# A change to a kernel

A Trainium2 kernel in Tile. Each change is traced through the code before it is run; then its result is given, and at the end why.

## The kernel

This version passes the check below. Parts that the changes do not touch are left out, as marked.

~~~python
import heapq
import math
from contextlib import ExitStack
import concourse.bass as bass
import concourse.tile as tile
from concourse import mybir
from concourse.masks import make_identity
from concourse._compat import with_exitstack
F32 = mybir.dt.float32
BF16 = mybir.dt.bfloat16
AF = mybir.ActivationFunctionType
ALU = mybir.AluOpType
AX = mybir.AxisListType
PSUM = bass.MemoryType.PSUM
P = 128
D = 256
NH = 16
HD = 16
BLK = 16
FF = 704
HF = FF // 2
FB = FF // BLK
HC = [i * 128 for i in range(5)] + [FF - 128]
LN_EPS = 1e-5
UP = 2.0**22
FLOOR = 2.0**22 + 2.0
BELOW = 1.0 - 2.0**-21
def blocks(ap, n=BLK):
    return ap.rearrange("p (g e) -> p g e", e=n)
# ... lines 30 to 39 stand in the diff
    def __init__(self):
        self.ops = []
        self.pools = {}
        self.last = {}
        self.readers = {}
    def pool(self, name, tiles):
# ... lines 46 to 51 stand in the diff
        for t in reads:
            if t in self.last:
                after.add(self.last[t])
        for t in writes:
            after.update(self.readers.get(t, ()))
            if t in self.last:
                after.add(self.last[t])
        for t in reads:
            self.readers.setdefault(t, []).append(i)
        for t in writes:
            self.last[t] = i
            self.readers[t] = []
        bufs = list(dict.fromkeys(t[0] for t in (*reads, *writes) if isinstance(t[0], Buf)))
        for b in bufs:
            b.users += 1
        self.ops.append(
            dict(engine=engine, us=us, rank=rank, fn=fn, bufs=bufs, port=port, table=table,
                 land=land, then=[], left=len(after), at=0.0)
        )
        for a in sorted(after):
            self.ops[a]["then"].append(i)
    def order(self):
# ... lines 74 to 79 left out
        table = None
# ... lines 81 to 87 left out
        pools = {k: list(v) for k, v in self.pools.items()}
        while left:
            moved = False
            for e, ready in waiting.items():
# ... lines 92 to 184 left out
):
    nc = tc.nc
    S, NB, _ = x.shape
    NJ = NB // P
    GT = S * P
    KC = D // P
    NV = D + 2 * NH
    wp = ctx.enter_context(tc.tile_pool(name="w", bufs=1))
    fp = ctx.enter_context(tc.tile_pool(name="f", bufs=1))
    ps = ctx.enter_context(tc.tile_pool(name="ps", bufs=1, space=PSUM))
    def one(shape, name, pool=wp, dtype=F32):
        return pool.tile(shape, dtype, tag=name, name=name)
    banks = [one([P, 512], f"bank{i}", ps) for i in range(8)]
    xs_of = [one([P, S, D], f"x{i}", fp) for i in range(8)]
    ident = one([P, P], "ident")
    make_identity(nc, ident)
    ident16 = one([P, P], "ident16", dtype=BF16)
# ... lines 202 to 215 stand in the diff
    wvz = one([P, KC, 2 * D], "wvz")
    bvz = one([P, 2 * D], "bvz")
    wqkB = one([P, KC, 2 * D], "wqkB")
    wvgB = one([P, KC, NV], "wvgB")
    woB = one([P, KC, D], "woB")
    bqkB = one([P, 2 * D], "bqkB")
# ... lines 222 to 233 stand in the diff
        nc.vector.scalar_tensor_tensor(
            xs, more, 1.0, xs, ALU.mult, ALU.add, accum_out=norms[key][0][:, s : s + 1]
        )
    def take_var(key, xs, s):
        sums, var = norms[key][:2]
        nc.scalar.activation(
            dev,
            xs,
            AF.Square,
            scale=-float(D),
# ... lines 244 to 257 stand in the diff
    def normalize(dst, xs, key, s):
        _, _, rstd, off = norms[key][:4]
# ... lines 260 to 275 stand in the diff
    def over_scales(a, src, rs):
# ... lines 277 to 477 stand in the diff
        made = [one(shape, f"{name}{i}", pool, dtype) for i in range(n)]
        plan.pool(name, made)
        return made
    plan.pool("mm", banks[:4])
    plan.pool("bank", banks[4:])
    plan.pool("x", xs_of)
    tiles("turned", 6, [P, KC, GT], fp)
    floored = tiles("xn", 2, [P, S * D // BLK, BLK + 1], fp)
    floored += tiles("h", 2, [P, FB, BLK + 1], fp)
    tiles("qax", 2, [P, S * D], fp)
    tiles("qmx", 1, [P, S * D], fp, BF16)
    tiles("sx", 3, [P, 3, S * D // BLK], fp)
    tiles("sil", 2, [P, HF], fp)
    tiles("qa", 4, [P, FF], fp)
    tiles("qm", 2, [P, FF], fp, BF16)
    tiles("sh", 5, [P, 3, FB], fp)
    tiles("hqT", 3, [P, 6, P], fp)
    tiles("tok", 1, [P, S, D], fp)
    tiles("vz", 1, [P, S, 2 * D], bp)
    tiles("e", 1, [P, S, D], bp)
    tiles("st", 2, [P, 2, S * NH], bp)
    tiles("qk", 1, [P, S, 2 * D], bp)
    tiles("vg", 2, [P, S, NV], bp)
    tiles("pp", 3, [P, S, D], bp)
    tiles("sc", 2, [P, S, S * NH], bp)
# ... lines 503 to 519 stand in the diff
                bank = plan.buf("bank")
                def pe(c=c, bank=bank):
                    for s in range(S):
                        nc.tensor.transpose(
                            bank.ap[:, s * P : (s + 1) * P],
                            view()[:, s, c * P : (c + 1) * P],
                            ident,
                        )
                def act(c=c, bank=bank):
                    nc.scalar.copy(dst.ap[:, c, :], bank.ap)
                op("PE", 0.55, at + 0.5 * c, pe, [(src, s) for s in parts], [(bank, 0)])
                op("ACT", 0.6, at + 1 + 0.5 * c, act, [(bank, 0)], [(dst, c)])
            return dst
# ... lines 533 to 559 left out
        def quantize(at, src, parts, a, m, q, us):
# ... lines 561 to 587 left out
            op(
# ... lines 589 to 594 left out
                port=True,
            )
            op(
# ... lines 598 to 605 left out
                port=True,
            )
        def blocks_of(b):
            return lambda: b.ap[:, :, :BLK]
        def attention_a(at):
            xT = turn(at, X, range(S), lambda: X.ap)
            key = ("f1", j)
            vz, e, st = plan.buf("vz"), plan.buf("e"), plan.buf("st")
            for s in range(S):
                bank = plan.buf("bank")
                op(
                    "PE",
# ... lines 618 to 624 stand in the diff
                    nc.vector.scalar_tensor_tensor(
                        vz.ap[:, s, :],
                        bank.ap,
                        norms["a", j][2][:, s : s + 1],
                        bvz,
# ... lines 630 to 639 stand in the diff
                    e.ap.rearrange("p i (n m) -> p (i n) m", m=HD),
                    AX.X,
                    ALU.add,
                )
                nc.vector.reciprocal(st.ap[:, 1, :], st.ap[:, 0, :])
                nc.vector.tensor_mul(st.ap[:, 1, :], st.ap[:, 1, :], st.ap[:, 0, :])
            op("DVE", 1.9, at + 14, ratio, [(e, 0)], [(st, 0)])
            def weigh():
                nc.gpsimd.tensor_mul(
                    e.ap.rearrange("p i (n m) -> p i n m", m=HD),
                    vz.ap[:, :, :D].rearrange("p i (n m) -> p i n m", m=HD),
                    over_blocks(st.ap[:, 1, :]).rearrange("p (i n) m -> p i n m", i=S),
                )
            op(
# ... lines 654 to 659 left out
                port=True,
            )
            for s in range(S):
                op(
# ... lines 664 to 669 left out
                    port=True,
# ... lines 671 to 700 left out
        def ffn_tile(at, k, s, xqT):
            h, qa, qm, sh = (plan.buf(p) for p in ("h", "qa", "qm", "sh"))
            for half in range(2):
                cols = slice(half * HF, (half + 1) * HF)
                g, u, sil = plan.buf("mm"), plan.buf("mm"), plan.buf("sil")
                def hidden(g=g, u=u, cols=cols):
                    for bank, w in ((g, wgT), (u, wuT)):
                        for c in range(KC):
                            nc.tensor.matmul(
                                bank.ap[:, :HF],
                                xqT.ap[:, c, s * P : (s + 1) * P],
                                w[:, c, cols],
                                start=(c == 0),
                                stop=(c == KC - 1),
                            )
                op(
                    "PE",
# ... lines 718 to 724 stand in the diff
                    "ACT",
                    0.46,
                    at + 2.5 + 2.4 * half,
                    lambda g=g, sil=sil: nc.scalar.activation(
                        sil.ap, g.ap[:, :HF], AF.Silu
# ... lines 730 to 732 left out
                    table="silu",
# ... lines 734 to 756 left out
            for i0, i1 in ((0, 4), (4, 6)):
                bank = plan.buf("bank")
# ... lines 759 to 767 left out
                op(
# ... lines 769 to 775 left out
                    [(bank, 0)],
                    [(hqT, i0)],
                )
            o = plan.buf("bank")
            def down():
                for i in range(6):
                    rows = slice(P // 2 if i == 5 else 0, P)
                    nc.tensor.matmul(
                        o.ap[:, :D],
                        hqT.ap[rows, i, :],
                        wdT[rows, i, :],
# ... lines 787 to 793 stand in the diff
                    "DVE",
                    0.5,
                    at + 22,
                    lambda: add_and_sum(key, xs(s), o.ap[:, :D], s),
                    [(o, 0)],
                    [(X, s), (key, "sum", s)],
                )
                variance(at + 23, key, s)
            else:
                op(
                    "DVE",
# ... lines 805 to 810 left out
                op(
# ... lines 812 to 815 left out
                    [(X, s)],
                    (),
                    land=4.0,
                )
        def attention_b(at):
            key = ("b", j)
            root(at, key)
            xT = turn(at, X, range(S), lambda: X.ap)
            def bias():
# ... lines 825 to 845 stand in the diff
                        "DVE",
                        ds,
                        at + 5 + 3 * s,
                        lambda bank=bank, n=n, bvec=bvec, dst=dst, s=s, rstd=rstd: (
                            nc.vector.scalar_tensor_tensor(
                                dst.ap[:, s, :],
                                bank.ap[:, :n],
                                rstd,
                                bvec,
                                ALU.mult,
# ... lines 856 to 862 stand in the diff
                pr = plan.buf("pp")
                def pairs(s=s, pr=pr):
                    nc.vector.tensor_mul(
                        pr.ap,
                        qk.ap[:, s : s + 1, :D].to_broadcast([P, S, D]),
                        qk.ap[:, :, D:],
                    )
                def score(s=s, pr=pr):
                    nc.vector.tensor_reduce(
                        sc.ap[:, s, :],
                        pr.ap.rearrange("p s (n e) -> p (s n) e", e=HD),
# ... lines 874 to 876 left out
                op(
# ... lines 878 to 883 left out
                    port=True,
# ... lines 885 to 924 left out
            def weigh():
                scs = sc.ap.rearrange("p s (t n) -> p s t n", n=NH)
                f = fac.ap[:, 1, :].rearrange("p (s f) -> p s f", s=S)
                shape = [P, S, S, NH]
                nc.gpsimd.tensor_mul(
                    scs, scs, f[:, :, :NH].unsqueeze(2).to_broadcast(shape)
                )
                nc.gpsimd.tensor_mul(
                    scs, scs, f[:, :, NH:].unsqueeze(1).to_broadcast(shape)
                )
# ... lines 935 to 944 left out
            for s in range(S):
# ... lines 946 to 952 left out
                op(
# ... lines 954 to 959 left out
                    port=True,
                )
                def mix(s=s, pv=pv):
                    half = S // 2
                    nc.vector.tensor_add(pv.ap[:, :half], pv.ap[:, :half], pv.ap[:, half:])
                    nc.vector.tensor_add(ob.ap[:, s, :], pv.ap[:, 0, :], pv.ap[:, 1, :])
                op("DVE", 1.15, at + 33 + 3 * s, mix, (), [(pv, 0), (ob, s)], port=True)
            oT = turn(at + 44, ob, range(S), lambda: ob.ap)
            key2 = ("f2", j)
            for s in range(S):
                o = plan.buf("bank")
                op(
                    "PE",
# ... lines 973 to 979 stand in the diff
                    "DVE",
                    0.5,
                    at + 47 + s,
                    lambda s=s, o=o: add_and_sum(key2, xs(s), o.ap[:, :D], s),
                    [(o, 0)],
                    [(X, s), (key2, "sum", s)],
# ... lines 986 to 988 left out
        xqT = ffn_in(24.0, 1)
# ... lines 990 to 992 left out
        xqT = ffn_in(194.0, 2)
# ... lines 994 to 997 left out
    order = plan.order()
# ... lines 999 to 1039 left out
        key = f"in_{i}_{name}_dram"
# ... lines 1041 to 1044 left out
    shape = _np.shape(inputs["L0_attn_a_x"])
# ... lines 1046 to 1050 left out
~~~

## The check

Each version is built for the chip and then run in the instruction-level simulator with its race detector on. The run must end, and the outputs must be finite and agree with the reference within bounds. A version can fail by a data race, a semaphore race, a deadlock, NaN or inf, wrong values, a read of memory that it has not written, or a refusal by the build. The simulator fills memory that was never written with NaN and refuses most reads of bytes that still belong to an earlier tile. Tile gives a tile its slot at its first write; tiles of one tag take their slots in the order in which the code first writes them, while other ready work may be reordered; a deadlock over slots is found when the kernel is built.

## Change 1, to the kernel above

~~~diff
--- before.py
+++ after.py
@@ -30,10 +30,10 @@
 def over_blocks(ap, n=BLK):
     return ap.unsqueeze(2).to_broadcast([ap.shape[0], ap.shape[1], n])
 class Buf:
-    def __init__(self, pool):
+    def __init__(self, pool, ap=None):
         self.pool = pool
         self.users = 0
-        self.ap = None
+        self.ap = ap
 class Plan:
     SYNC = 0.12
     LAND = {"SP": 2.2}
@@ -46,6 +46,8 @@
         self.pools[name] = list(tiles)
     def buf(self, pool):
         return Buf(pool)
+    def given(self, pool, i):
+        return Buf(pool, self.pools[pool].pop(i))
     def op(self, engine, us, rank, fn, reads=(), writes=(), port=False, table=None, land=0.0):
         i = len(self.ops)
         after = set()
@@ -202,14 +204,10 @@
     nc.vector.tensor_copy(ident16, ident)
     ones = one([P, P], "ones")
     nc.gpsimd.memset(ones, 1.0)
-    nhalf = one([P, S], "nhalf")
+    nhalf = one([P, 2, S], "nhalf")
     nc.gpsimd.memset(nhalf, -0.5)
     def load_x(dst, j):
         nc.sync.dma_start(dst, x[:, j * P : (j + 1) * P, :].rearrange("s p d -> p s d"))
-    def load_wT(dst, src):
-        nc.scalar.dma_start(dst, src.rearrange("(c p) n -> p c n", p=P))
-    def load_row(dst, src):
-        nc.scalar.dma_start(dst, src.unsqueeze(0).to_broadcast([P, src.shape[0]]))
     wgT = one([P, KC, FF], "wgT")
     wuT = one([P, KC, FF], "wuT")
     wdT = one([P, 6, D], "wdT")
@@ -222,12 +220,13 @@
     bvgB = one([P, NV], "bvgB")
     boB = one([P, D], "boB")
     lb = one([P, 1], "lb")
+    norm_tiles = {k: one([P, NJ, 6, S], f"norms_{k}") for k in ("a", "f1", "b", "f2")}
+    moments = one([P, NJ, S, 2], "moments")
+    half_moments = one([P, 6], "half_moments")
     norms = {
-        (k, j): t
-        for i, k in enumerate(("a", "f1", "b", "f2"))
-        for t4 in [one([P, NJ, 6, S], f"norms_{k}")]
+        (k, j): [t[:, j, n, :] for n in range(6)]
+        for k, t in norm_tiles.items()
         for j in range(NJ)
-        for t in [[t4[:, j, n, :] for n in range(6)]]
     }
     dev = one([P, D], "dev")
     def add_and_sum(key, xs, more, s):
@@ -244,14 +243,16 @@
             bias=sums[:, s : s + 1],
             accum_out=var[:, s : s + 1],
         )
-    def take_rstd(key):
-        sums, var, y, off, v, t = norms[key]
-        nc.gpsimd.tensor_scalar(v, var, 1.0 / D**3, LN_EPS, ALU.mult, ALU.add)
-        nc.gpsimd.tensor_tensor(y, v, nhalf, ALU.pow)
+    def root_of(v, y, t, half):
+        nc.gpsimd.tensor_tensor(y, v, half, ALU.pow)
         nc.gpsimd.tensor_mul(t, y, y)
         nc.gpsimd.tensor_mul(t, t, v)
         nc.gpsimd.tensor_scalar(t, t, -0.5, 1.5, ALU.mult, ALU.add)
         nc.gpsimd.tensor_mul(y, y, t)
+    def take_rstd(key):
+        sums, var, y, off, v, t = norms[key]
+        nc.gpsimd.tensor_scalar(v, var, 1.0 / D**3, LN_EPS, ALU.mult, ALU.add)
+        root_of(v, y, t, nhalf[:, 0, :])
         if key[0] != "b":
             nc.gpsimd.tensor_mul(off, sums, y)
             nc.gpsimd.tensor_scalar(off, off, -1.0 / D, 0.0, ALU.mult, ALU.add)
@@ -260,16 +261,6 @@
         nc.scalar.activation(
             dst, xs, AF.Identity, scale=rstd[:, s : s + 1], bias=off[:, s : s + 1]
         )
-    def center(w, n, name):
-        mm = banks[0]
-        for c in range(KC):
-            nc.tensor.matmul(
-                mm[:, :n], ones, w[:, c, :], start=(c == 0), stop=(c == KC - 1)
-            )
-        for c in range(KC):
-            nc.vector.scalar_tensor_tensor(
-                w[:, c, :], mm[:, :n], -1.0 / D, w[:, c, :], ALU.mult, ALU.add
-            )
     def to_scales(src, amax, rs):
         nc.vector.tensor_reduce(amax, src, AX.X, ALU.max, apply_absolute_value=True)
         nc.vector.reciprocal(rs, amax)
@@ -277,201 +268,11 @@
         nc.vector.scalar_tensor_tensor(
             blocks(a), over_blocks(rs), -6.0 * BELOW, src, ALU.mult, ALU.mult
         )
-    def to_blocks(src, amax, sc, rs, a):
-        nc.vector.tensor_reduce(
-            amax, blocks(src), AX.X, ALU.max, apply_absolute_value=True
-        )
-        nc.vector.tensor_scalar(sc, amax, 1.0 / 6.0, 1e-12, ALU.mult, ALU.max)
-        nc.vector.reciprocal(rs, sc)
-        nc.vector.scalar_tensor_tensor(
-            blocks(a), blocks(src), -BELOW, over_blocks(rs), ALU.mult, ALU.mult
-        )
     def to_steps(m, a):
         nc.scalar.activation(m, a, AF.Abs, scale=UP)
     def to_grid(dst, a, m):
         nc.vector.scalar_tensor_tensor(a, m, FLOOR, a, ALU.max, ALU.add)
         nc.vector.scalar_tensor_tensor(dst, m, FLOOR, a, ALU.max, ALU.subtract)
-    def prepare_ffn(pool):
-        R = FF // 8
-        def quantize(dst, src, p, n, name):
-            g = n // BLK
-            amax, sc, rs = (
-                pool.tile([P, FF // BLK], F32, tag=t, name=t + name, bufs=2)[:p, :g]
-                for t in ("wamax", "wsc", "wrs")
-            )
-            a = pool.tile([P, FF], F32, tag="wa", name="wa" + name, bufs=2)[:p, :n]
-            m = pool.tile([P, FF], BF16, tag="wm", name="wm" + name, bufs=2)[:p, :n]
-            to_blocks(src, amax, sc, rs, a)
-            to_steps(m, a)
-            to_grid(a, a, m)
-            nc.gpsimd.tensor_mul(blocks(dst), blocks(a), over_blocks(sc))
-        for w, wT, name in ((w_gate, wgT, "g"), (w_up, wuT, "u")):
-            for i in range(4):
-                raw = pool.tile([P, FF], F32, tag="wraw", name=f"w{name}{i}")[:R, : 2 * D]
-                nc.gpsimd.dma_start(
-                    raw.rearrange("p (t k) -> p t k", t=2),
-                    w[2 * R * i : 2 * R * (i + 1), :].rearrange("(t p) k -> p t k", p=R),
-                )
-                wq = pool.tile([P, FF], F32, tag="wq", name=f"wq{name}{i}")[:R, : 2 * D]
-                quantize(wq, raw, R, 2 * D, f"{name}{i}")
-                tp = banks[4 + i % 2]
-                for c in range(KC):
-                    for t in range(2):
-                        nc.tensor.transpose(
-                            tp[:, (2 * c + t) * R : (2 * c + t + 1) * R],
-                            wq[:, t * D + c * P : t * D + (c + 1) * P],
-                            ident[:R, :R],
-                        )
-                nc.scalar.copy(
-                    wT[:, :, 2 * R * i : 2 * R * (i + 1)],
-                    tp[:, : 4 * R].rearrange("p (c n) -> p c n", c=2),
-                )
-        for i in range(2):
-            raw = pool.tile([P, FF], F32, tag="wraw", name=f"wd{i}")
-            nc.gpsimd.dma_start(raw, w_down[i * P : (i + 1) * P, :])
-            wq = pool.tile([P, FF], F32, tag="wq", name=f"wqd{i}")
-            quantize(wq, raw, P, FF, f"d{i}")
-            for h in range(2):
-                tp = banks[4 + h]
-                for c in range(3):
-                    at = HC[3 * h + c]
-                    nc.tensor.transpose(
-                        tp[:, c * P : (c + 1) * P], wq[:, at : at + P], ident
-                    )
-                nc.scalar.copy(
-                    wdT[:, 3 * h : 3 * h + 3, i * P : (i + 1) * P],
-                    tp[:, : 3 * P].rearrange("p (c n) -> p c n", c=3),
-                )
-    def attention_a_sums():
-        with tc.tile_pool(name="a1", bufs=1) as ap1:
-            wqkA = one([P, KC, 2 * D], "wqkA", ap1)
-            load_wT(wqkA[:, :, :D], a_wqT)
-            load_wT(wqkA[:, :, D:], a_wkT)
-            bcol = one([P, 4], "bcol", ap1)
-            nc.scalar.dma_start(bcol[:, 0:2], a_bq.rearrange("(c p) -> p c", p=P))
-            nc.scalar.dma_start(bcol[:, 2:4], a_bk.rearrange("(c p) -> p c", p=P))
-            wnat = one([P, 2, KC, D], "wnat", ap1)
-            load_wT(wnat[:, 0], a_wq)
-            load_wT(wnat[:, 1], a_wk)
-            mapT = one([P, KC, P], "mapT", ap1)
-            nc.gpsimd.memset(mapT, 0.0)
-            for h in range(NH):
-                o = (h % 8) * HD
-                nc.gpsimd.dma_start(mapT[o : o + HD, h // 8, o : o + HD], a_mapT[h])
-            load_wT(wvz[:, :, :D], a_wvT)
-            load_row(bvz[:, :D], a_bv)
-            load_wT(wqkB[:, :, :D], b_wqT)
-            load_wT(wqkB[:, :, D:], b_wkT)
-            load_wT(wvgB[:, :, :D], b_wvT)
-            load_wT(wvgB[:, :, D : D + NH], b_wrT)
-            load_wT(wvgB[:, :, D + NH :], b_wwT)
-            load_wT(woB, b_woT)
-            load_row(bqkB[:, :D], b_bq)
-            load_row(bqkB[:, D:], b_bk)
-            load_row(bvgB[:, :D], b_bv)
-            load_row(bvgB[:, D : D + NH], b_br)
-            load_row(bvgB[:, D + NH :], b_bw)
-            load_row(boB, b_bo)
-            grow = one([P, 2 * D], "grow", ap1)
-            load_row(grow[:, :D], a_bq)
-            load_row(grow[:, D:], a_bk)
-            xna = [one([P, S, D + 1], f"xna{i}", ap1) for i in range(2)]
-            for t in xna:
-                nc.gpsimd.memset(t[:, :, D:], 1.0)
-            gram = banks[6:8]
-            for j in range(NJ):
-                key = ("a", j)
-                xj = xs_of[j % 8]
-                load_x(xj, j)
-                for s in range(S):
-                    nc.vector.tensor_reduce(
-                        norms[key][0][:, s : s + 1], xj[:, s, :], AX.X, ALU.add
-                    )
-                    take_var(key, xj[:, s, :], s)
-                take_rstd(key)
-                xn = xna[j % 2]
-                for s in range(S):
-                    normalize(xn[:, s, :D], xj[:, s, :], key, s)
-                for s in range(S):
-                    edge = dict(start=(j + s == 0), stop=(j == NJ - 1 and s == S - 1))
-                    for c in range(KC):
-                        nc.tensor.matmul(
-                            gram[c][:, : D + 1 - c * P],
-                            xn[:, s, c * P : (c + 1) * P],
-                            xn[:, s, c * P :],
-                            **edge,
-                        )
-            prepare_ffn(ap1)
-            g00 = one([P, P], "g00", ap1)
-            nc.vector.tensor_copy(g00, gram[0][:, :P])
-            g01 = one([P, P], "g01", ap1)
-            nc.vector.tensor_scalar_mul(g01, gram[0][:, P:D], 2.0)
-            g11 = one([P, P], "g11", ap1)
-            nc.vector.tensor_copy(g11, gram[1][:, :P])
-            sums = one([P, KC], "sums", ap1)
-            nc.vector.tensor_scalar_mul(sums[:, 0:1], gram[0][:, D : D + 1], 2.0)
-            nc.vector.tensor_scalar_mul(sums[:, 1:2], gram[1][:, P : P + 1], 2.0)
-            prod = one([P, KC, 2 * D], "prod", ap1)
-            for c in range(KC):
-                mm = banks[c]
-                if c == 0:
-                    nc.tensor.matmul(mm, g00, wqkA[:, 0, :], start=True, stop=True)
-                else:
-                    nc.tensor.matmul(mm, g01, wqkA[:, 0, :], start=True, stop=False)
-                    nc.tensor.matmul(mm, g11, wqkA[:, 1, :], start=False, stop=True)
-                nc.vector.scalar_tensor_tensor(
-                    prod[:, c, :], grow, sums[:, c : c + 1], mm, ALU.mult, ALU.add
-                )
-            nc.vector.tensor_mul(prod, prod, wqkA)
-            part = one([P, 2], "part", ap1)
-            nc.vector.tensor_reduce(
-                part, prod.rearrange("p c (t m) -> p t c m", t=2), AX.XY, ALU.add
-            )
-            tot = banks[2]
-            nc.tensor.matmul(tot[:, 0:2], ones, part, start=True, stop=True)
-            nc.vector.tensor_mul(grow, grow, grow)
-            ssq = one([P, 2], "ssq", ap1)
-            nc.vector.tensor_reduce(
-                ssq, grow.rearrange("p (t m) -> p t m", t=2), AX.X, ALU.add
-            )
-            nc.vector.scalar_tensor_tensor(
-                ssq, ssq, float(NJ * S * P), tot[:, 0:2], ALU.mult, ALU.add
-            )
-            rn = one([P, 2], "rn", ap1)
-            nc.scalar.activation(rn, ssq, AF.Sqrt)
-            nc.vector.reciprocal(rn, rn)
-            nc.vector.tensor_mul(ssq, ssq, rn)
-            nc.vector.tensor_mul(ssq, ssq, rn)
-            nc.vector.tensor_reduce(lb, ssq, AX.X, ALU.add)
-            nc.vector.tensor_scalar(
-                lb, lb, -0.5, -math.log(HD), ALU.mult, ALU.add
-            )
-            bmat = one([P, 4, P], "bmat", ap1)
-            nc.vector.tensor_copy(bmat, bcol.unsqueeze(2).to_broadcast([P, 4, P]))
-            def fold(dst, lhs):
-                for t in range(2):
-                    mm = banks[t]
-                    for c in range(KC):
-                        nc.tensor.matmul(
-                            mm[:, c * P : (c + 1) * P],
-                            lhs(t, c),
-                            mapT[:, c, :],
-                            start=True,
-                            stop=True,
-                        )
-                    if t == 0:
-                        nc.vector.tensor_scalar_mul(dst, mm[:, :D], rn[:, 0:1])
-                    else:
-                        nc.vector.scalar_tensor_tensor(
-                            dst, mm[:, :D], rn[:, 1:2], dst, ALU.mult, ALU.add
-                        )
-            for e in range(KC):
-                fold(wvz[:, e, D:], lambda t, c: wnat[:, t, c, e * P : (e + 1) * P])
-            fold(bvz[:, D:], lambda t, c: bmat[:, 2 * t + c, :])
-            center(wvz, 2 * D, "vz")
-            center(wqkB, 2 * D, "qkB")
-            center(wvgB, NV, "vgB")
-    attention_a_sums()
     bp = ctx.enter_context(tc.tile_pool(name="b", bufs=1))
     plan = Plan()
     def tiles(name, n, shape, pool, dtype=F32):
@@ -503,17 +304,472 @@
     tiles("fac", 2, [P, 3, S * 2 * NH], bp)
     for t in floored:
         nc.gpsimd.memset(t[:, :, BLK:], 6e-12)
+    kept = {j: plan.given("x", 0) for j in range(len(xs_of))}
+    def first_pass():
+        op = plan.op
+        GRAM = [plan.given("bank", 2) for _ in range(KC)]
+        gram = [b.ap for b in GRAM]
+        XN = [plan.given(p, 0) for p in ("vg", "vg", "vz", "qk")]
+        for b in XN:
+            nc.gpsimd.memset(b.ap[:, :, D : D + 1], 1.0)
+        WQK, PROD, WNAT = (plan.given("pp", 0) for _ in range(3))
+        wqkA, prod = (
+            b.ap.rearrange("p s d -> p (s d)").rearrange("p (c n) -> p c n", c=KC)
+            for b in (WQK, PROD)
+        )
+        wnat = WNAT.ap.rearrange("p (t c) d -> p t c d", t=2)
+        MK, GROW, MAPT, G = (plan.given(p, 0) for p in ("e", "tok", "sc", "fac"))
+        mk = MK.ap[:, :KC, :]
+        bmat = MK.ap[:, KC:, :].rearrange("p s d -> p (s d)").rearrange("p (t n) -> p t n", t=4)
+        grow = GROW.ap[:, :2, :].rearrange("p s d -> p (s d)")
+        mkb = GROW.ap[:, 2, :]
+        mapT = MAPT.ap.rearrange("p s f -> p (s f)").rearrange("p (c n) -> p c n", c=KC)
+        g00, g01, g11 = (G.ap[:, i, :] for i in range(3))
+        bcol = one([P, 4], "bcol")
+        dense = one([P, KC, HD], "dense")
+        mask = one([P, 8], "mask")
+        sums, part, ssq, bsq, rn = (
+            one([P, 2], t) for t in ("sums", "part", "ssq", "bsq", "rn")
+        )
+        AHEAD = -300.0
+        def rows(dst, src):
+            return lambda: nc.sync.dma_start(
+                dst, src.rearrange("(c p) n -> p c n", p=P)
+            )
+        def over_rows(dst, src):
+            return lambda: nc.sync.dma_start(
+                dst, src.unsqueeze(0).to_broadcast([P, src.shape[0]])
+            )
+        def columns(dst, src):
+            return lambda: nc.sync.dma_start(dst, src.rearrange("(c p) -> p c", p=P))
+        for at, token, fn in (
+            (16.0, (WQK, 0), rows(wqkA[:, :, :D], a_wqT)),
+            (16.1, (WQK, 0), rows(wqkA[:, :, D:], a_wkT)),
+            (
+                10.0,
+                ("dense", 0),
+                lambda: nc.sync.dma_start(
+                    dense, a_mapT.rearrange("(c h) d m -> (h d) c m", c=KC)
+                ),
+            ),
+            (10.1, ("bcol", 0), columns(bcol[:, 0:2], a_bq)),
+            (10.2, ("bcol", 0), columns(bcol[:, 2:4], a_bk)),
+            (10.3, (WNAT, 0), rows(wnat[:, 0], a_wq)),
+            (10.4, (WNAT, 0), rows(wnat[:, 1], a_wk)),
+            (16.2, (GROW, 0), over_rows(grow[:, :D], a_bq)),
+            (16.3, (GROW, 0), over_rows(grow[:, D:], a_bk)),
+            (16.4, ("wvz v", 0), rows(wvz[:, :, :D], a_wvT)),
+            (16.5, ("bvz v", 0), over_rows(bvz[:, :D], a_bv)),
+            (22.0, ("wqkB", 0), rows(wqkB[:, :, :D], b_wqT)),
+            (22.1, ("wqkB", 0), rows(wqkB[:, :, D:], b_wkT)),
+            (24.0, ("wvgB", 0), rows(wvgB[:, :, :D], b_wvT)),
+            (24.1, ("wvgB", 0), rows(wvgB[:, :, D : D + NH], b_wrT)),
+            (24.2, ("wvgB", 0), rows(wvgB[:, :, D + NH :], b_wwT)),
+            (34.0, ("woB", 0), rows(woB, b_woT)),
+            (34.1, ("bB", 0), over_rows(bqkB[:, :D], b_bq)),
+            (34.2, ("bB", 0), over_rows(bqkB[:, D:], b_bk)),
+            (34.3, ("bB", 0), over_rows(bvgB[:, :D], b_bv)),
+            (34.4, ("bB", 0), over_rows(bvgB[:, D : D + NH], b_br)),
+            (34.5, ("bB", 0), over_rows(bvgB[:, D + NH :], b_bw)),
+            (34.6, ("bB", 0), over_rows(boB, b_bo)),
+        ):
+            op("SP", 0.7, AHEAD + at, fn, (), [token], land=3.0)
+        order = [(j + NJ // 2) % NJ for j in range(NJ)]
+        for n, j in enumerate(order):
+            X = kept[j % len(xs_of)]
+            xj = X.ap
+            own = [(X, s) for s in range(S)]
+            op(
+                "SP",
+                1.8,
+                AHEAD + 3.0 * n - 40.0,
+                lambda xj=xj, j=j: load_x(xj, j),
+                (),
+                own,
+                land=3.0,
+            )
+            def stats(xj=xj, j=j):
+                for s in range(S):
+                    nc.vector.bn_stats(half_moments, xj[:, s, :])
+                    nc.vector.bn_aggr(moments[:, j, s, :], half_moments)
+            op("DVE", 2.35, AHEAD + 3.0 * n, stats, own, [("moments", j)])
+            if n == 0 or n % 2:
+                js = slice(j - 1 if n > 1 else j, j + 1)
+                def roots(js=js):
+                    mean, var = (moments[:, js, :, i] for i in range(2))
+                    y, off, v, t = (norm_tiles["a"][:, js, i, :] for i in range(2, 6))
+                    nc.gpsimd.tensor_scalar(v, var, 1.0, LN_EPS, ALU.mult, ALU.add)
+                    root_of(v, y, t, nhalf[:, : js.stop - js.start, :])
+                    nc.gpsimd.tensor_mul(off, mean, y)
+                    nc.gpsimd.tensor_scalar(off, off, -1.0, 0.0, ALU.mult, ALU.add)
+                js = range(js.start, js.stop)
+                op(
+                    "POOL",
+                    3.3,
+                    AHEAD + 3.0 * n + 3,
+                    roots,
+                    [("moments", i) for i in js],
+                    [(("a", i), "rstd") for i in js],
+                )
+            xn = XN[n % len(XN)]
+            for s in range(S):
+                op(
+                    "ACT",
+                    0.6,
+                    AHEAD + 3.0 * n + 8,
+                    lambda xj=xj, xn=xn, j=j, s=s: normalize(
+                        xn.ap[:, s, :D], xj[:, s, :], ("a", j), s
+                    ),
+                    [(X, s), (("a", j), "rstd")],
+                    [(xn, s)],
+                )
+            def products(n=n, xn=xn):
+                for s in range(S):
+                    edge = dict(
+                        start=(n + s == 0), stop=(n == NJ - 1 and s == S - 1)
+                    )
+                    for c in range(KC):
+                        nc.tensor.matmul(
+                            gram[c][:, : D + 1 - c * P],
+                            xn.ap[:, s, c * P : (c + 1) * P],
+                            xn.ap[:, s, c * P : D + 1],
+                            **edge,
+                        )
+            op(
+                "PE",
+                2.95,
+                AHEAD + 3.0 * n + 9,
+                products,
+                [(xn, s) for s in range(S)],
+                [(b, 0) for b in GRAM],
+            )
+        def quantize(at, load, p, n):
+            raw, a, m, w = (plan.buf(t) for t in ("hqT", "qa", "qm", "sh"))
+            g = n // BLK
+            def ap(b):
+                whole = b.ap if len(b.ap.shape) == 2 else b.ap.rearrange("p c n -> p (c n)")
+                return whole[:p, :n]
+            def sc(i):
+                return w.ap[:p, i, :g]
+            op("SP", 0.7, at - 8, lambda: load(ap(raw)), (), [(raw, 0)], land=3.0)
+            op(
+                "DVE",
+                0.9 + n / 1000.0,
+                at,
+                lambda: scales(ap(raw), sc(0), sc(1), sc(2)),
+                [(raw, 0)],
+                [(w, 0)],
+            )
+            op(
+                "DVE",
+                0.15 + n / 1000.0,
+                at + 1,
+                lambda: over_scales(ap(a), blocks(ap(raw)), sc(2)),
+                [(raw, 0), (w, 0)],
+                [(a, 0)],
+                port=True,
+            )
+            op(
+                "ACT",
+                0.2 + n / 1200.0,
+                at + 2,
+                lambda: to_steps(ap(m), ap(a)),
+                [(a, 0)],
+                [(m, 0)],
+            )
+            op(
+                "DVE",
+                0.3 + n / 500.0,
+                at + 3,
+                lambda: to_grid(ap(a), ap(a), ap(m)),
+                [(m, 0)],
+                [(a, 0)],
+                port=True,
+            )
+            op(
+                "POOL",
+                0.2 + n / 550.0,
+                at + 5,
+                lambda: nc.gpsimd.tensor_mul(
+                    blocks(ap(a)), blocks(ap(a)), over_blocks(sc(1))
+                ),
+                [(w, 0)],
+                [(a, 0)],
+                port=True,
+            )
+            return a
+        def scales(src, amax, sc, rs):
+            nc.vector.tensor_reduce(
+                amax, blocks(src), AX.X, ALU.max, apply_absolute_value=True
+            )
+            nc.vector.tensor_scalar(amax, amax, 6e-12, 0.0, ALU.max, ALU.add)
+            nc.vector.tensor_scalar(sc, amax, 1.0 / 6.0, 0.0, ALU.mult, ALU.add)
+            nc.vector.reciprocal(rs, amax)
+        R = FF // 8
+        for t, (w, wT) in enumerate(((w_gate, wgT), (w_up, wuT))):
+            for i in range(4):
+                at = -40.0 + 12.0 * i + 6.0 * t
+                def load(dst, w=w, i=i):
+                    nc.sync.dma_start(
+                        dst.rearrange("p (t k) -> p t k", t=2),
+                        w[2 * R * i : 2 * R * (i + 1), :].rearrange(
+                            "(t p) k -> p t k", p=R
+                        ),
+                    )
+                a = quantize(at, load, R, 2 * D)
+                tp = plan.buf("bank")
+                def turn(a=a, tp=tp):
+                    for c in range(KC):
+                        for t in range(2):
+                            nc.tensor.transpose(
+                                tp.ap[:, (2 * c + t) * R : (2 * c + t + 1) * R],
+                                a.ap[:R, t * D + c * P : t * D + (c + 1) * P],
+                                ident[:R, :R],
+                            )
+                op("PE", 0.6, at + 8, turn, [(a, 0)], [(tp, 0)])
+                op(
+                    "ACT",
+                    0.45,
+                    at + 9,
+                    lambda wT=wT, i=i, tp=tp: nc.scalar.copy(
+                        wT[:, :, 2 * R * i : 2 * R * (i + 1)],
+                        tp.ap[:, : 4 * R].rearrange("p (c n) -> p c n", c=2),
+                    ),
+                    [(tp, 0)],
+                    [(f"w{t}", i)],
+                )
+        for i in range(2):
+            at = 8.0 + 6.0 * i
+            a = quantize(
+                at,
+                lambda dst, i=i: nc.sync.dma_start(dst, w_down[i * P : (i + 1) * P, :]),
+                P,
+                FF,
+            )
+            for h in range(2):
+                tp = plan.buf("bank")
+                def turn(a=a, tp=tp, h=h):
+                    for c in range(3):
+                        at = HC[3 * h + c]
+                        nc.tensor.transpose(
+                            tp.ap[:, c * P : (c + 1) * P], a.ap[:, at : at + P], ident
+                        )
+                op("PE", 0.5, at + 8, turn, [(a, 0)], [(tp, 0)])
+                op(
+                    "ACT",
+                    0.45,
+                    at + 9,
+                    lambda tp=tp, h=h, i=i: nc.scalar.copy(
+                        wdT[:, 3 * h : 3 * h + 3, i * P : (i + 1) * P],
+                        tp.ap[:, : 3 * P].rearrange("p (c n) -> p c n", c=3),
+                    ),
+                    [(tp, 0)],
+                    [("wd", 2 * i + h)],
+                )
+        op(
+            "DVE",
+            0.2,
+            AHEAD,
+            lambda: nc.vector.tensor_reduce(mask, blocks(ident), AX.X, ALU.add),
+            (),
+            [("mask", 0)],
+        )
+        shape = [P, KC, 8, HD]
+        op(
+            "POOL",
+            0.8,
+            AHEAD + 20.0,
+            lambda: nc.gpsimd.tensor_mul(
+                mapT.rearrange("p c (h m) -> p c h m", m=HD),
+                dense.unsqueeze(2).to_broadcast(shape),
+                mask.unsqueeze(1).unsqueeze(3).to_broadcast(shape),
+            ),
+            [("dense", 0), ("mask", 0)],
+            [(MAPT, 0)],
+            port=True,
+        )
+        op(
+            "DVE",
+            0.6,
+            AHEAD + 22.0,
+            lambda: nc.vector.tensor_copy(bmat, bcol.unsqueeze(2).to_broadcast([P, 4, P])),
+            [("bcol", 0)],
+            [(MK, "b")],
+        )
+        def fold(at, dst, token, lhs):
+            mm = plan.buf("mm")
+            def pe():
+                for c in range(KC):
+                    nc.tensor.matmul(
+                        mm.ap[:, c * P : (c + 1) * P],
+                        lhs(c),
+                        mapT[:, c, :],
+                        start=True,
+                        stop=True,
+                    )
+            op(
+                "PE",
+                0.6,
+                at,
+                pe,
+                [(MAPT, 0), (WNAT, 0), (MK, "b")],
+                [(mm, 0)],
+            )
+            op(
+                "ACT",
+                0.4,
+                at + 1,
+                lambda: nc.scalar.copy(dst, mm.ap[:, :D]),
+                [(mm, 0)],
+                [token],
+            )
+        def center(at, w, n, tokens):
+            mm = plan.buf("mm")
+            def pe():
+                for c in range(KC):
+                    nc.tensor.matmul(
+                        mm.ap[:, :n], ones, w[:, c, :], start=(c == 0), stop=(c == KC - 1)
+                    )
+            def dve():
+                for c in range(KC):
+                    nc.vector.scalar_tensor_tensor(
+                        w[:, c, :], mm.ap[:, :n], -1.0 / D, w[:, c, :], ALU.mult, ALU.add
+                    )
+            op("PE", 0.2 + n / 290.0, at, pe, tokens, [(mm, 0)])
+            op("DVE", 0.2 + n / 450.0, at + 2, dve, [(mm, 0)], tokens)
+        for e in range(KC):
+            for t, dst, token in (
+                (0, wvz[:, e, D:], ("wvz z", 0)),
+                (1, mk[:, e, :], (MK, "m")),
+            ):
+                fold(
+                    AHEAD + 20.0 + 8.0 * e + 4.0 * t,
+                    dst,
+                    token,
+                    lambda c, t=t, e=e: wnat[:, t, c, e * P : (e + 1) * P],
+                )
+        for t, dst, token in ((0, bvz[:, D:], ("bvz z", 0)), (1, mkb, (GROW, "m"))):
+            fold(AHEAD + 36.0 + 4.0 * t, dst, token, lambda c, t=t: bmat[:, 2 * t + c, :])
+        center(AHEAD + 44.0, wvz, 2 * D, [("wvz z", 0), ("wvz v", 0)])
+        center(AHEAD + 46.0, mk, D, [(MK, "m")])
+        center(AHEAD + 50.0, wqkB, 2 * D, [("wqkB", 0)])
+        center(AHEAD + 54.0, wvgB, NV, [("wvgB", 0)])
+        FIRST = AHEAD - 50.0
+        squares = plan.buf("qa")
+        def sum_biases():
+            v = squares.ap[:, : 2 * D]
+            nc.vector.tensor_mul(v, grow, grow)
+            nc.vector.tensor_reduce(
+                bsq, v.rearrange("p (t m) -> p t m", t=2), AX.X, ALU.add
+            )
+        op(
+            "DVE", 1.4, AHEAD + 30.0, sum_biases, [(GROW, 0)], [(squares, 0), ("bsq", 0)], port=True
+        )
+        def take_g00():
+            nc.vector.tensor_copy(g00, gram[0][:, :P])
+        def take_rest():
+            nc.vector.tensor_scalar_mul(g01, gram[0][:, P:D], 2.0)
+            nc.vector.tensor_copy(g11, gram[1][:, :P])
+        def take_sums():
+            nc.vector.tensor_scalar_mul(sums[:, 0:1], gram[0][:, D : D + 1], 2.0)
+            nc.vector.tensor_scalar_mul(sums[:, 1:2], gram[1][:, P : P + 1], 2.0)
+        op("DVE", 0.28, FIRST, take_g00, [(b, 0) for b in GRAM], [(G, 0)])
+        op("DVE", 0.55, FIRST, take_rest, [(b, 0) for b in GRAM], [(G, 1)])
+        op("DVE", 0.3, FIRST, take_sums, [(b, 0) for b in GRAM], [(G, 2)])
+        for c in range(KC):
+            mm = plan.buf("mm")
+            def weigh(c=c, mm=mm):
+                if c == 0:
+                    nc.tensor.matmul(mm.ap, g00, wqkA[:, 0, :], start=True, stop=True)
+                else:
+                    nc.tensor.matmul(mm.ap, g01, wqkA[:, 0, :], start=True, stop=False)
+                    nc.tensor.matmul(mm.ap, g11, wqkA[:, 1, :], start=False, stop=True)
+            op("PE", 1.0 + 0.9 * c, FIRST, weigh, [(G, c), (WQK, 0)], [(mm, 0)])
+            op(
+                "DVE",
+                0.75,
+                FIRST,
+                lambda c=c, mm=mm: nc.vector.scalar_tensor_tensor(
+                    prod[:, c, :],
+                    grow,
+                    sums[:, c : c + 1],
+                    mm.ap,
+                    ALU.mult,
+                    ALU.add,
+                ),
+                [(mm, 0), (GROW, 0), (G, 2)],
+                [(PROD, c)],
+            )
+        def sum_products():
+            nc.vector.tensor_mul(prod, prod, wqkA)
+            nc.vector.tensor_reduce(
+                part, prod.rearrange("p c (t m) -> p t c m", t=2), AX.XY, ALU.add
+            )
+        op("DVE", 2.5, FIRST, sum_products, [(WQK, 0)], [(PROD, 0), (PROD, 1), ("part", 0)])
+        tot = plan.buf("mm")
+        op(
+            "PE",
+            0.4,
+            FIRST,
+            lambda: nc.tensor.matmul(tot.ap[:, 0:2], ones, part, start=True, stop=True),
+            [("part", 0)],
+            [(tot, 0)],
+        )
+        op(
+            "DVE",
+            0.2,
+            FIRST,
+            lambda: nc.vector.scalar_tensor_tensor(
+                ssq, bsq, float(NJ * S * P), tot.ap[:, 0:2], ALU.mult, ALU.add
+            ),
+            [("bsq", 0), (tot, 0)],
+            [("ssq", 0)],
+        )
+        op(
+            "ACT",
+            0.3,
+            FIRST,
+            lambda: nc.scalar.activation(rn, ones[:, 0:2], AF.Sqrt),
+            [(b, 0) for b in GRAM],
+            [("rn", 0)],
+            table="sqrt",
+        )
+        op(
+            "ACT",
+            0.3,
+            FIRST,
+            lambda: nc.scalar.activation(rn, ssq, AF.Sqrt),
+            [("ssq", 0)],
+            [("rn", 0)],
+            table="sqrt",
+        )
+        def join(dst, more):
+            nc.vector.tensor_scalar_mul(dst, dst, rn[:, 0:1])
+            nc.vector.scalar_tensor_tensor(dst, more, rn[:, 1:2], dst, ALU.mult, ALU.add)
+        def join_weights():
+            nc.vector.reciprocal(rn, rn)
+            join(wvz[:, :, D:], mk)
+        def join_biases():
+            join(bvz[:, D:], mkb)
+            nc.vector.tensor_mul(ssq, ssq, rn)
+            nc.vector.tensor_mul(ssq, ssq, rn)
+            nc.vector.tensor_reduce(lb, ssq, AX.X, ALU.add)
+            nc.vector.tensor_scalar(lb, lb, -0.5, -math.log(HD), ALU.mult, ALU.add)
+        op("DVE", 1.4, FIRST, join_weights, [(MK, "m")], [("rn", 0), ("wvz z", 0)])
+        op("DVE", 1.4, FIRST, join_biases, [(GROW, "m"), ("rn", 0)], [("ssq", 0), ("bvz z", 0), ("lb", 0)])
+    first_pass()
     PERIOD = 70.0
     def group(j):
         base = PERIOD * j
-        X = plan.buf("x")
+        X = kept[j] if j in kept else plan.buf("x")
         def op(engine, us, at, fn, reads=(), writes=(), **kw):
             plan.op(engine, us, base + at, fn, reads, writes, **kw)
         def xs(s):
             return X.ap[:, s, :]
         def load():
             load_x(X.ap, j)
-        op("SP", 0.7, -60.0, load, (), [(X, s) for s in range(S)], land=4.0)
+        if j not in kept:
+            op("SP", 0.7, -60.0, load, (), [(X, s) for s in range(S)], land=4.0)
         def turn(at, src, parts, view):
             dst = plan.buf("turned")
             for c in range(KC):
@@ -618,7 +874,7 @@
                     1.85,
                     at + 2 + 2 * s,
                     lambda s=s, bank=bank: project(bank, 2 * D, xT, s, wvz),
-                    [(xT, 0), (xT, 1)],
+                    [(xT, 0), (xT, 1), ("wvz z", 0), ("wvz v", 0)],
                     [(bank, 0)],
                 )
                 def drain(s=s, bank=bank):
@@ -630,10 +886,25 @@
                         ALU.mult,
                         ALU.add,
                     )
-                op("DVE", 0.76, at + 4 + 2 * s, drain, [(bank, 0)], [(vz, s)])
+                op(
+                    "DVE",
+                    0.76,
+                    at + 4 + 2 * s,
+                    drain,
+                    [(bank, 0), (("a", j), "rstd"), ("bvz z", 0), ("bvz v", 0)],
+                    [(vz, s)],
+                )
             def exp():
                 nc.scalar.activation(e.ap, vz.ap[:, :, D:], AF.Exp, bias=lb)
-            op("ACT", 1.2, at + 12, exp, [(vz, s) for s in range(S)], [(e, 0)], table="exp")
+            op(
+                "ACT",
+                1.2,
+                at + 12,
+                exp,
+                [(vz, s) for s in range(S)] + [("lb", 0)],
+                [(e, 0)],
+                table="exp",
+            )
             def ratio():
                 nc.vector.tensor_reduce(
                     st.ap[:, 0, :],
@@ -718,7 +989,8 @@
                     2.38,
                     at + 2.4 * half,
                     hidden,
-                    [(xqT, 0), (xqT, 1)],
+                    [(xqT, 0), (xqT, 1)]
+                    + [(w, 2 * half + i) for w in ("w0", "w1") for i in range(2)],
                     [(g, 0), (u, 0)],
                 )
                 op(
@@ -787,7 +1059,14 @@
                         start=(i == 0),
                         stop=(i == 5),
                     )
-            op("PE", 2.95, at + 19, down, [(hqT, 0), (hqT, 4)], [(o, 0)])
+            op(
+                "PE",
+                2.95,
+                at + 19,
+                down,
+                [(hqT, 0), (hqT, 4)] + [("wd", i) for i in range(4)],
+                [(o, 0)],
+            )
             if k == 1:
                 key = ("b", j)
                 op(
@@ -825,21 +1104,29 @@
                 nc.gpsimd.tensor_add(
                     X.ap, X.ap, boB.unsqueeze(1).to_broadcast([P, S, D])
                 )
-            op("POOL", 2.6, at + 3, bias, (), [(X, s) for s in range(S)], port=True)
+            op(
+                "POOL",
+                2.6,
+                at + 3,
+                bias,
+                [("bB", 0)],
+                [(X, s) for s in range(S)],
+                port=True,
+            )
             qk, vg, sc, fac = (plan.buf(p) for p in ("qk", "vg", "sc", "fac"))
             for s in range(S):
                 a, b = plan.buf("bank"), plan.buf("bank")
                 rstd = norms[key][2][:, s : s + 1]
-                for bank, n, w, bvec, dst, us, ds in (
-                    (a, 2 * D, wqkB, bqkB, qk, 1.85, 0.76),
-                    (b, NV, wvgB, bvgB, vg, 1.08, 0.52),
+                for bank, n, w, bvec, dst, us, ds, name in (
+                    (a, 2 * D, wqkB, bqkB, qk, 1.85, 0.76, "wqkB"),
+                    (b, NV, wvgB, bvgB, vg, 1.08, 0.52, "wvgB"),
                 ):
                     op(
                         "PE",
                         us,
                         at + 3 + 3 * s,
                         lambda bank=bank, n=n, w=w, s=s: project(bank, n, xT, s, w),
-                        [(xT, 0), (xT, 1)],
+                        [(xT, 0), (xT, 1), (name, 0)],
                         [(bank, 0)],
                     )
                     op(
@@ -856,7 +1143,7 @@
                                 ALU.add,
                             )
                         ),
-                        [(bank, 0), (key, "rstd")],
+                        [(bank, 0), (key, "rstd"), ("bB", 0)],
                         [(dst, s)],
                     )
             for s in range(S):
@@ -973,7 +1260,7 @@
                     1.0,
                     at + 46 + s,
                     lambda s=s, o=o: project(o, D, oT, s, woB),
-                    [(oT, 0), (oT, 1)],
+                    [(oT, 0), (oT, 1), ("woB", 0)],
                     [(o, 0)],
                 )
                 op(
~~~

### Trace

1. Hunks in order.
- `Buf` takes an `ap`; `Plan.given` pops a fixed tile out of a plan pool.
- `nhalf` becomes [P, 2, S]; `load_wT` and `load_row` go.
- `norm_tiles` gets a name; `moments` [P, NJ, S, 2] and `half_moments` [P, 6] are new.
- `root_of` is split out of `take_rstd`.
- `center`, `to_blocks`, `prepare_ffn`, `attention_a_sums` and pool `a1` go, and with them the written order that put all preparation before the groups.
- `kept` and `first_pass` are added as plan ops. `first_pass` borrows banks 6 and 7, `vg` twice, `vz`, `qk`, `pp` three times, `e`, `tok`, `sc` and `fac`.
- `group` uses `kept[j]` and skips the load for j < 8.
- Seven group ops gain read tokens for weights, biases, `lb` and rstd.

2. How `Plan.op` orders. A read gets an edge only `if t in self.last`, so only from a writer declared earlier. A write gets `after.update(self.readers.get(t, ()))`, so it follows every reader declared earlier. Tile then derives its semaphores from the emitted order. The body of `order()` is left out, including how it treats a `Buf` that already has `ap`.

3. Shapes of the borrowed tiles. `nc.scalar.copy(dst.ap[:, c, :], bank.ap)` matches GT to 512 columns, so S = 4.
- `pp` has 4·256 = 1024 elements, giving [2, 512] for `wqkA` and `prod`, and [2, 2, 256] for `wnat`.
- `e`: `mk` is rows 0–1; `bmat` is rows 2–3 = 512 = 4·128.
- `tok`: `grow` is 512 wide, `mkb` is row 2.
- `sc` has 4·64 = 256 = 2·128 for `mapT`; `fac` rows are 4·32 = 128 wide for `g00`, `g01`, `g11`.
- XN needs 257 columns; `vg` has 288, `vz` and `qk` have 512.
- `hqT` has 768 ≥ 704.
`given("bank", 2)` twice pops banks 6 and 7 from [4, 5, 6, 7]. Every view fits.

4. Does `kept` hold the right x at the end? For NJ = 16, `order` is 8..15, 0..7 and `kept[j % 8]` is last loaded with j = 0..7. The reload writes `own`, which follows the earlier stats and normalize readers. For NJ = 8 each tile is loaded once. NJ is not printed; NJ = 32 would leave 8..15 in the tiles.

5. Who writes rstd and off before `normalize` reads them? The writer is `roots`, under `if n == 0 or n % 2:` with `js = slice(j - 1 if n > 1 else j, j + 1)`. With NJ = 16:
- n = 0, j = 8: `roots` covers slice(8, 9) and is declared before the normalize ops, which get their edge.
- n = 1, j = 9: n > 1 is false, slice(9, 10), same order.
- n = 2, j = 10: the condition is false, so no `roots` is declared. The four ACT ops are still declared, reading `(("a", 10), "rstd")`. That token is not in `self.last`, so no edge is made; the ops are recorded in `self.readers`.
- n = 3, j = 11: `roots` covers slice(10, 12) and writes the tokens for 10 and 11. The write rule places it after the four normalize ops of j = 10.
- n = 14, j = 6 repeats n = 2; n = 15, j = 7 covers slice(6, 8).
So for n = 2, 4, …, 14 the plan forces `normalize` ahead of the op that produces its operands. The n = 2 case arises for any NJ ≥ 4.

6. Does anything else write those bytes? `normalize` uses `scale=rstd[:, s : s + 1], bias=off[:, s : s + 1]`, that is `norm_tiles["a"][:, 10, 2, s]` and `[:, 10, 3, s]`. `stats` writes only `half_moments` and `moments`. The former writer, `take_rstd(("a", j))`, went with `attention_a_sums`. No memset touches `norms_a`. Tile sees a read followed by a write and orders them that way, so the two accesses are ordered and no race is reported.

7. What do the bytes hold? `norms_a` has its own tag in `wp`, bufs = 1, and `a1` is gone, so no earlier tile held the slot. By the plan's times, `roots` for n = 0 starts near 1.8 + 3.0 + 2.35 ≈ 7.2, while the third load lands near 5.4 + 3.0 = 8.4. The tile therefore has its slot by then, subject to the unprinted `order()`. Row j = 10 is never-written memory, which the simulator fills with NaN. Scale and bias are NaN, so `xn.ap[:, s, :D]` of `XN[2]` is NaN.

8. Where the NaN goes. `products` for n = 2 accumulates with `start` false into banks 6 and 7, so both gram sums are NaN. It passes through `g00`, `g01`, `g11`, `sums`, `prod`, `part`, `tot`, `ssq` and `rn`. `join` then multiplies `wvz[:, :, D:]` and `bvz[:, D:]` by `rn`, and `lb` comes from `ssq`. Every group's `exp` reads `vz[:, :, D:]` and `lb`, so all outputs are affected.

9. PSUM groups. `gram[0]` takes 257 columns and `gram[1]` 129, each alone in its bank, with `start` at n + s = 0 only. `fold` issues two `start=True, stop=True` matmuls into disjoint columns of one bank. The Trainium skill, PSUM — Partial Sum Buffer, states that the first-matmul flag clears written-bits and not data; nothing accumulates here, so both halves survive. `center` uses at most 512 columns.

10. Engine legality. The new GpSimd ops (`roots`, the `mapT` product, the scale multiply, the memset of the `XN` tiles) touch SBUF only. `center.dve`, the `prod` op and the `ssq` op each take one PSUM tensor input. The new DMAs on `nc.sync` are plain fp32 copies without cast. `nhalf[:, :k, :]` is [P, k, 4], equal in shape to `v`.

11. Quantization. `rs = 1/amax` with `over_scales` at `-6.0 * BELOW` equals the old `1/(amax/6)` times `-BELOW`; the floor 6e-12/6 = 1e-12 matches. `mapT` is `dense` times `mask`, where `mask[p, h]` is 1 for h = p // 16, which rebuilds the block diagonal and writes all 256 columns.

12. Remaining tokens. `hidden` half 0 uses columns 0–351 = pieces 0 and 1 of 176 columns; half 1 uses pieces 2 and 3, matching `2 * half + i`. `down` reads all four `wd` tokens. `join_weights` writes `("wvz z", 0)` after `center`, and `join_biases` reads `("rn", 0)` after the reciprocal. Group `drain` ops are declared after `first_pass`, so their rstd reads do get edges. The first-pass ops that free the borrowed tiles draw on `mm`, `qa` and banks 4 and 5; whether those can all be held at once depends on the unprinted allocation. The growth of `wp` is under 1 KiB per partition for NJ = 16.

13. Weighing. The fault of steps 5 to 7 is certain on every schedule, because the plan's own write-after-read edge imposes it. It is met at the third x tile, before any group work. The printed lines show no build refusal or deadlock. The bytes were never owned by another tile, so the forecast is NaN arising in `normalize` and spreading through gram to the outputs. A refusal of that same read as unwritten memory is the second most likely report.

Verdict before the run: it produces NaN or inf (chance of passing: 3 in 100).

### Result

The version read memory that it had not written, or went out of bounds.

~~~text
RuntimeError: Attempt to read data for sbuf tensor norms_a_103 (id: 30) accessed memory that's uninitialized
~~~

## Trying a fix

Step 5 found this fault: `roots` for even `n` from 2 is declared only after its normalizes. `norms_a_103` (id 30) is likely the `norms_a` tile whose unwritten `rstd` and `off` they read. Declaring `roots` for every tile supplies the missing edge; no other printed place shows the slip.

~~~diff
--- before.py
+++ after.py
@@ -394,22 +394,19 @@
                     nc.vector.bn_aggr(moments[:, j, s, :], half_moments)
             op("DVE", 2.35, AHEAD + 3.0 * n, stats, own, [("moments", j)])
-            if n == 0 or n % 2:
-                js = slice(j - 1 if n > 1 else j, j + 1)
-                def roots(js=js):
-                    mean, var = (moments[:, js, :, i] for i in range(2))
-                    y, off, v, t = (norm_tiles["a"][:, js, i, :] for i in range(2, 6))
-                    nc.gpsimd.tensor_scalar(v, var, 1.0, LN_EPS, ALU.mult, ALU.add)
-                    root_of(v, y, t, nhalf[:, : js.stop - js.start, :])
-                    nc.gpsimd.tensor_mul(off, mean, y)
-                    nc.gpsimd.tensor_scalar(off, off, -1.0, 0.0, ALU.mult, ALU.add)
-                js = range(js.start, js.stop)
-                op(
-                    "POOL",
-                    3.3,
-                    AHEAD + 3.0 * n + 3,
-                    roots,
-                    [("moments", i) for i in js],
-                    [(("a", i), "rstd") for i in js],
-                )
+            def roots(js=slice(j, j + 1)):
+                mean, var = (moments[:, js, :, i] for i in range(2))
+                y, off, v, t = (norm_tiles["a"][:, js, i, :] for i in range(2, 6))
+                nc.gpsimd.tensor_scalar(v, var, 1.0, LN_EPS, ALU.mult, ALU.add)
+                root_of(v, y, t, nhalf[:, : js.stop - js.start, :])
+                nc.gpsimd.tensor_mul(off, mean, y)
+                nc.gpsimd.tensor_scalar(off, off, -1.0, 0.0, ALU.mult, ALU.add)
+            op(
+                "POOL",
+                3.3,
+                AHEAD + 3.0 * n + 3,
+                roots,
+                [("moments", j)],
+                [(("a", j), "rstd")],
+            )
             xn = XN[n % len(XN)]
             for s in range(S):
~~~

Each `roots` now reads its own moments and is declared before the four normalize ops, so every rstd read finds a writer. Widths of one were already used at `n` 0 and 1, and no tile is added. The extra POOL ops may shift the plan's order. The remaining risk is a fault later in the first pass, or in the borrowed tiles' release, that the first read hid; a pass is likely. Chance of passing: 83 in 100.

The patched version passed the check.

The pass confirms that declaring `roots` on every trip closes the uninitialized read; the patched version was not run on a chip. It cures the order. It gives up part of the change: from n = 2 one `roots` no longer serves two tiles. The pairing could stay if the `normalize` and `products` ops of both tiles were declared after `roots`, inside the `if`.

## Why change 1 failed

The deciding rule comes from the code: `Plan.op` gives a read an edge only `if t in self.last`, and puts a write after `self.readers.get(t, ())`. In the original kernel `take_rstd(key)` stood before `normalize` on every trip.

A chip would be harmed too (not run): the code would use leftover SBUF bytes as scale and bias, and they would enter the `gram` sums.

The trace in hindsight. The cause was right; the predicted manner, NaN, was not. Steps 5 and 6 decided it.

Step 7, "so `xn.ap[:, s, :D]` of `XN[2]` is NaN", and step 13, "so the forecast is NaN arising in `normalize`", missed the manner: the message shows the read refused as uninitialized, the report ranked second. Step 8's spread was not run.

Step 1, "Seven group ops gain read tokens", is false: nine do. Step 12 is wrong to say that the ops which free the borrowed tiles draw on "banks 4 and 5": in `first_pass` only the transposes of the FFN weights call `plan.buf("bank")`, and they touch no borrowed tile.

Step 7's times and step 12's allocation doubt rested on the left-out `order()`; NJ = 16 was a guess. The patched version keeps the borrowed tiles and the `kept` scheme and passes, so the doubts of steps 4 and 12 close in the simulator. No second fault showed.

To carry over. When a producer is batched so that it is declared only on some trips, in a planner that draws edges in declaration order, check on a skipped trip that the writer of each token is declared before its readers. Here the read of never-written rows of a tile was refused at the read itself and did not surface as NaN.
